# A change to a kernel

A Trainium2 kernel in raw Bass. Each change is traced through the code before it is run; then its result is given, and at the end why.

## The inputs

The reference program's inputs, by name, type and shape:

~~~text
x: float32 [2, 512, 128]
cond_1024: float32 [2, 128]
L0_cond_wi: float32 [128, 128]
L0_cond_ni: float32 [128]
L0_cond_wf: float32 [128, 128]
L0_cond_nf: float32 [128]
L0_cond_wg: float32 [128, 128]
L0_cond_ng: float32 [128]
L0_cond_wo: float32 [128, 128]
L0_cond_no_: float32 [128]
L0_cond_gn: float32 [128]
L0_cond_wm1: float32 [1024, 128]
L0_cond_nm1: float32 [128]
L0_cond_wm2: float32 [128, 512]
L0_cond_nm2: float32 [512]
L0_cond_wa0: float32 [128, 128]
L0_cond_na0: float32 [128]
L0_cond_wa1: float32 [1152, 128]
L0_cond_na1: float32 [128]
L0_cond_wa2: float32 [128, 576]
L0_cond_na2: float32 [576]
L0_cond_wa3: float32 [768, 128]
L0_cond_ba3: float32 [768]
L0_cond_na3: float32 [128]
L0_cond_wr: float32 [768]
L0_cond_wa4: float32 [768, 768]
L0_cond_ba4: float32 [768]
L0_cond_na4: float32 [768]
L1_cond_Wqkv: float32 [128, 384]
L1_cond_Wproj: float32 [128, 128]
L1_cond_bproj: float32 [128]
L1_cond_W1: float32 [128, 512]
L1_cond_b1: float32 [512]
L1_cond_W2: float32 [512, 128]
L1_cond_b2: float32 [128]
L1_cond_g1: float32 [128]
L1_cond_be1: float32 [128]
L1_cond_g2: float32 [128]
L1_cond_be2: float32 [128]
L1_cond_Wada: float32 [128, 768]
L1_cond_bada: float32 [768]
~~~

## The kernel

This version passes the check below. Parts that the changes do not touch are left out, as marked.

~~~python
from contextlib import ExitStack
import numpy as np
import concourse.bass as bass
import concourse.mybir as mybir
FP32 = mybir.dt.float32
BF16 = mybir.dt.bfloat16
ALU = mybir.AluOpType
ACT = mybir.ActivationFunctionType
AX = mybir.AxisListType
P = 128
B = 2
L = 512
D = 128
NT = L // P
H = 16
HD = D // H
MLP = 4 * D
# ... lines 18 to 20 left out
OC = OUT6 // P
MAGIC = 12582912.0
# ... lines 23 to 32 left out
MW, MW_N = _spans(("wi", D), ("wf", D), ("wg", D), ("wo", D), ("wm1", 2 * MLP), ("wm2", MLP))
LW, LW_N = _spans(("Wada", OUT6), ("Wqkv", 3 * D), ("Wproj", D), ("W1", MLP), ("W2", MLP))
CR, CR_N = _spans(("c", D), ("na0", D), ("na1", D), ("na2", ADAC * P), ("na3", D), ("ba3", OUT6),
                  ("wr", OUT6), ("na4", OUT6), ("sel", 2 * P))
BR, BR_N = _spans(("ni", D), ("nf", D), ("ng", D), ("gn", D), ("no", D), ("nm1", D), ("nm2", MLP),
                  ("ba4", OUT6))
# ... lines 39 to 44 stand in the diff
          "wg": D * D, "wo": D * D, "wm1": 2 * MLP * D, "wm2": D * MLP, "wa4": OUT6 * OUT6}
Q_PART = [0, 0, 1, 1, 0, 2]
K_PART = [0, 1, 0, 1, 2, 0]
SROWS = HD * len(Q_PART)
XROWS = SROWS + 3
ROWS = P // B
HG = 4
NG = H // HG
QK_SCALE = (HD ** -0.5, 1.0)
S_ITEMS = [(0, 0, 4), (1, 0, 2), (1, 2, 2)] + [(2, j, 1) for j in range(HG)] + [(3, j, 1) for j in range(HG)]
N_GROUPS = B * NG
def _rotation():
# ... lines 57 to 63 left out
    return {what: k for k, what in enumerate(order)}
NUMBER = _rotation()
S_BANKS = (4, 5, 7)
E_OLD = {2: 3, 4: 4}
E_NEW = {6: 0, 8: 1, 10: 2}
# ... lines 69 to 75 stand in the diff
    "pr_pe", "prod_ready", "pv_pe", "pv_ready", "qk_pe", "rest_ready", "s_pe", "s_used",
    "sg_ready", "silu_c", "st_pe", "stack_init", "stored", "uhT_pe", "uh_ready", "v_ones", "v_pe", "v_ready",
    "w1_pe", "w2_pe", "wm1_pe", "wm2_pe", "wsum_ready", "wtot_pe", "x2_ready", "xh_ready", "xhatT_pe",
    "xhat_ready", "xmT_ready", "y_ready"]
def build(nc, x, cond_w, wa4, cond_rows, main_w, l1_w, bcast_rows, cols, rows1, consts, out):
    with ExitStack() as ctx:
        def allocator(stack):
            return lambda name, shape, dt=FP32: stack.enter_context(nc.sbuf_tensor(name, shape, dt))
        ps = ctx.enter_context(nc.psum_tensor("ps", [P, 8 * 512], FP32))
        def bank(i, n=1):
            return ps[:, i * 512:(i + n) * 512]
        sb = allocator(ctx)
        k_f = sb("k_f", [P, KC_N])
        k_b = sb("k_b", [P, KC_N], BF16)
        ones = sb("ones", [P, P])
        mhalf = sb("mhalf", [P, 8])
        lw = sb("lw", [P, LW_N])
        ccol = sb("ccol", [P, CC_N])
        row1 = sb("row1", [1, R1_N])
        xs = sb("xs", [P, B * NT, D])
        xhat = sb("xhat", [P, B * NT, D])
        bnst = sb("bnst", [P, B * NT, 6])
        bnmv = sb("bnmv", [P, B * NT, 2])
        veps = sb("veps", [P, B * NT])
        rstd = sb("rstd", [P, B * NT])
        scT = sb("scT", [P, B])
        modc = sb("modc", [P, 4, B])
        gcol = sb("gcol", [P, 2, B])
        scol = sb("scol", [P, 2, B])
        wproj_g = sb("wproj_g", [P, B, D])
        bproj_g = sb("bproj_g", [1, B, D])
        w2_g = sb("w2_g", [P, B, MLP])
        b2_g = sb("b2_g", [1, B, D])
        xmT = [sb(f"xmT{b}", [P, L]) for b in range(B)]
        QS = [sb(f"QS{b}", [P, H, L], BF16) for b in range(B)]
# ... lines 111 to 118 left out
        mt = allocator(main)
        mwq = mt("mwq", [P, MW_N], BF16)
        brow = mt("brow", [P, BR_N])
        par = mt("par", [P, B, OUT6])
        ssq = [mt(f"ssq{b}", [P, 5, NT]) for b in range(B)]
        vms = [mt(f"vms{b}", [P, 5, NT]) for b in range(B)]
        rms = [mt(f"rms{b}", [P, 5, NT]) for b in range(B)]
        amax = [mt(f"amax{b}", [P, 3, NT]) for b in range(B)]
        guard = [mt(f"guard{b}", [P, NT]) for b in range(B)]
        stepq = [mt(f"stepq{b}", [P, 3, NT]) for b in range(B)]
        minv = [mt(f"minv{b}", [P, 3, NT]) for b in range(B)]
        dq = [mt(f"dq{b}", [P, 3, NT]) for b in range(B)]
        junk = mt("junk", [P, 2 * ADA])
        wsum = mt("wsum", [P, 16])
# ... lines 133 to 138 stand in the diff
        ct = allocator(cond)
        crow = ct("crow", [B, CR_N])
        cw = ct("cw", [P, CW_N])
        cwq = ct("cwq", [P, CW_N], BF16)
        w4 = ct("w4", [P, OC, OUT6])
        w4q = ct("w4q", [P, OC, OUT6], BF16)
# ... lines 145 to 148 left out
        cxq = ct("cxq", [P, OC, B], BF16)
        cs = ct("cs", [B, 6, 8])
        dq4 = ct("dq4", [P, B])
        mw = ct("mw", [P, MW_N])
# ... lines 153 to 170 left out
        PT = [sb("PT0", [P, 5, 1024])]
# ... lines 172 to 178 left out
        S = {n: ctx.enter_context(nc.semaphore(n)) for n in SEMAPHORES}
# ... lines 180 to 189 left out
        def tiles(b):
            return slice(b * NT, (b + 1) * NT)
# ... lines 192 to 210 left out
        RMS = 5
        block = ctx.enter_context(nc.Block())
        def stack_parts(queue, b, i):
            stack, parts, done = ((QS[b], Q_PART, q_stacked[b]), (KS[b], K_PART, k_stacked[b]))[i]
            for want in range(3):
                queue.wait_ge((S["part0"], S["part1"], S["part2"])[want], 2 * b + i + 1)
                for slot in [s for s, p in enumerate(parts) if p == want]:
                    first = b * ROWS + slot * HD
                    queue.dma_start(stack[first:first + HD, :, :], part[b][i][want][:, :]).then_inc(done, 16)
        @block.sync
        def _(sp):
            sp.dma_start(crow[:, :], cond_rows).then_inc(S["ld_rows"], 16)
            for i, name in enumerate(("wa0", "wa1", "wa2", "wa3")):
                sp.dma_start(cw[:, slice(*CW[name])], cond_w[:, slice(*CW[name])]).then_inc(ld_cw[i], 16)
                if i == 0:
                    sp.dma_start(k_f[:, :], consts).then_inc(S["ld_const"], 16)
                    sp.dma_start(ccol[:, :], cols).then_inc(S["ld_col"], 16)
            sp.dma_start(xs[:, :, :], x.rearrange("p (t d) -> p t d", d=D)).then_inc(S["ld_x"], 16)
# ... lines 229 to 233 left out
            sp.dma_start(mw[:, :], main_w).then_inc(S["ld_mainw"], 16)
            sp.dma_start(brow[:, :], bcast_rows.to_broadcast([P, BR_N])).then_inc(S["ld_bcast"], 16)
            sp.dma_start(row1[:, :], rows1).then_inc(S["ld_l1"], 16)
            sp.dma_start(lw[:, :], l1_w).then_inc(S["ld_l1"], 16)
            for b in range(B):
                sp.wait_ge(S["stack_init"], B)
# ... lines 240 to 246 left out
            for b in range(B):
                sp.wait_ge(S["y_ready"], b + 1)
                sp.dma_start(out[:, b * NT * D:(b + 1) * NT * D].rearrange("p (t d) -> p t d", d=D),
                             xs[:, tiles(b), :]).then_inc(S["stored"], 16)
            sp.wait_ge(S["stored"], 16 * B)
        @block.gpsimd
        def _(pool):
            nc.gpsimd.memset(ones[:, :], 1.0).then_inc(S["consts_set"], 1)
# ... lines 255 to 257 left out
            def root(r, v):
                return nc.gpsimd.tensor_tensor(r, v, mhalf[0:v.shape[0], 0:v.shape[-1]], ALU.pow)
            def low(dst, src, name):
                c = WCOL[name]
                nc.gpsimd.tensor_scalar(dst, src, whalf[:, 1, c:c + 1], None, ALU.is_lt).then_inc(S["low_ready"], 1)
            def c_root(n, k):
                pool.wait_ge(S["c_mean"], n + 1)
                root(cs_of(k, 2), cs_of(k, 1)).then_inc(S["c_root"], 1)
            c_root(0, 0)
            c_root(1, 1)
            pool.wait_ge(S["half_ready"], 2)
            for name in ("wa2", "wa3"):
                a, z = CW[name]
                low(cwq[:, a:z], cw[:, a:z], name)
# ... lines 272 to 318 stand in the diff
            def magnitudes(src, name, c=0):
                nc.scalar.activation(junk[:, 0:src.shape[-1]], src, ACT.Abs,
                                     accum_out=wsum[:, WCOL[name] + c:WCOL[name] + c + 1]
                                     ).then_inc(S["wsum_ready"], 1)
            act.wait_ge(S["ld_rows"], 16)
            nc.scalar.activation(cy[:, 0:D], crow_of("c"), ACT.Silu).then_inc(S["silu_c"], 1)
            act.wait_ge(S["ld_col"], 16)
            nc.scalar.activation(scT[:, :], ccol[:, slice(*CC["cT"])], ACT.Silu).then_inc(S["silu_c"], 1)
            act.wait_ge(S["silu_c"], 1)
            nc.scalar.activation(junk[0:B, 0:D], cy[:, 0:D], ACT.Square, accum_out=cs_of(0, 0)).then_inc(S["c_ssq"], 1)
            for i, name in enumerate(("wa0", "wa1", "wa2", "wa3")):
                act.wait_ge(ld_cw[i], 16)
                act.wait_ge(S["c_ssq"], 1)
                if i:
                    act.wait_ge(S["wsum_ready"], i)
                magnitudes(cw[:, slice(*CW[name])], name)
            act.wait_ge(S["c_row"], 1)
            act.wait_ge(S["wsum_ready"], 4)
# ... lines 337 to 339 left out
            for c in range(3):
                act.wait_ge(ld_w4[0], 16)
                act.wait_ge(S["wsum_ready"], 4 + c)
                magnitudes(w4[:, c, :], "wa4", c)
            act.wait_ge(S["c_mm"], 2)
            act.wait_ge(S["c_scale"], 2)
            nc.scalar.activation(cg[:, 0:ADA], bank(1, 3)[0:B, 0:ADA], ACT.Silu, scale=cs_of(1, 7)
                                 ).then_inc(S["c_gate"], 1)
            act.wait_ge(S["c_row"], 2)
            act.wait_ge(S["wsum_ready"], 7)
# ... lines 350 to 352 left out
            for c in range(3, OC):
                act.wait_ge(ld_w4[1], 16)
                act.wait_ge(S["wsum_ready"], 4 + c)
                magnitudes(w4[:, c, :], "wa4", c)
            act.wait_ge(S["c_row"], 3)
            act.wait_ge(S["wsum_ready"], 10)
# ... lines 359 to 372 stand in the diff
                                 ).then_inc(S["c_ssq"], 1)
            act.wait_ge(S["c_ssq"], 6)
            act.wait_ge(S["mod_pe"], 1)
            nc.scalar.activation(modraw[:, :], bank(4)[:, 16:16 + 4 * B], ACT.Copy).then_inc(S["mod_copied"], 1)
# ... lines 377 to 382 stand in the diff
                for t in ts:
                    old = ssqs[0] - (ring - 1 if width == D or ssqs[0] > 4 * B * NT else 0)
                    if old > 0:
                        act.wait_ge(S["m_ssq"], old)
                    at = ssqs[0] % ring * width
                    nc.scalar.activation(junk[:, at:at + width], src(t), ACT.Square,
                                         accum_out=ssq[b][:, stage, t:t + 1]).then_inc(S["m_ssq"], 1)
                    ssqs[0] += 1
            def to_columns(dst, src, n):
                act.wait_ge(S["m_tr"], n + 1)
                nc.scalar.activation(dst, src, ACT.Copy, bias=-MAGIC).then_inc(S["m_xq"], 1)
# ... lines 394 to 399 left out
            def gate(b, j, fn, done):
                act.wait_ge(S["m_mm"], 3 * b + j + 1)
                for t in range(NT):
                    ins = nc.scalar.activation(fg[b][:, j, t, :], bank(4 * b + (3, 0, 1)[j])[:, tok(t)], fn,
                                               scale=dq[b][:, j, t:t + 1])
# ... lines 405 to 409 left out
            for b in range(B):
                act.wait_ge(S["fT_pe"], b + 1)
                nc.scalar.activation(fT[b][:, :], bank(4 * b + 2), ACT.Copy).then_inc(S["fT_ready"], 1)
                gate(b, 2, ACT.Silu, S["g_ready"])
            for b in range(B):
                act.wait_ge(S["hrow_pe"], b + 1)
# ... lines 416 to 426 left out
            for t in range(NT + 1):
                for b in range(B):
                    if t < NT:
# ... lines 430 to 432 left out
                        nc.scalar.activation(sg[b][t % 2][:, :], bank(4 * b + 2 * (t % 2)), ACT.Silu,
                                             scale=dq[b][:, 0, t:t + 1]).then_inc(S["sg_ready"], 1)
                    if t >= 1:
                        act.wait_ge(S["prod_ready"], B * (t - 1) + b + 1)
                        squares(lambda t: prod[b][t % 2][:, :], b, 4, MLP, [t - 1])
            for b in range(B):
                act.wait_ge(S["uhT_pe"], b + 1)
                for c in range(MLP // P):
                    nc.scalar.activation(xh[b][:, c, :], bank(4 * b + c), ACT.Copy, bias=-MAGIC
# ... lines 442 to 448 stand in the diff
            for b in range(B):
                for i in range(2):
                    act.wait_ge(S["qk_pe"], 2 * b + i + 1)
                    nc.scalar.activation(part[b][i][0][:, :], bank(4 * b + 2 + i), ACT.Copy,
                                         scale=QK_SCALE[i]).then_inc(S["part0"], 1)
                for i in range(2):
                    act.wait_ge(S["rest_ready"], 2 * b + i + 1)
                    nc.scalar.activation(part[b][i][1][:, :], rest[b][i][:, :], ACT.Copy).then_inc(S["part1"], 1)
                act.wait_ge(S["v_pe"], b + 1)
                nc.scalar.activation(V1[b][:, :, :, 0:HD].rearrange("p t h d -> p (t h) d"),
                                     bank(4 * b).rearrange("p (n d) -> p n d", d=HD), ACT.Copy
# ... lines 460 to 471 left out
            for n in range(N_GROUPS + 3):
                if n >= 3:
# ... lines 474 to 476 left out
                    nc.scalar.activation(pvs[(n - 3) % 2][:, :], bank(6), ACT.Copy).then_inc(S["pv_ready"], 1)
# ... lines 478 to 481 left out
            for b in range(B):
                act.wait_ge(S["atT_pe"], b + 1)
                nc.scalar.activation(xmT[b][:, :], bank(4 * b), ACT.Copy).then_inc(S["atT_ready"], 1)
            for b in range(B):
                act.wait_ge(S["xhatT_pe"], B + b + 1)
                nc.scalar.activation(xmT[b][:, :], bank(4 * b + 2), ACT.Identity, bias=scol[:, 1, b:b + 1],
                                     scale=gcol[:, 1, b:b + 1]).then_inc(S["xmT_ready"], 1)
            for b in range(B):
                for c in range(MLP // P):
                    act.wait_ge(S["w1_pe"], 4 * b + c + 1)
                    nc.scalar.activation(hid[b][:, c * L:(c + 1) * L], bank(4 * b + (c + 3) % 4), ACT.Gelu,
                                         bias=ccol[:, CC["b1"][0] + c:CC["b1"][0] + c + 1]
                                         ).then_inc(S["gelu_ready"], 1)
        @block.vector
        def _(dve):
            seq = [0]
            def then(ins):
                seq[0] += 1
                ins.then_inc(S["dve_seq"], 1)
                dve.wait_ge(S["dve_seq"], seq[0])
            V = nc.vector
            def means(first, n, total, i):
# ... lines 504 to 511 stand in the diff
                                ).then_inc(S["half_ready"], 1)
                dve.wait_ge(S["half_ready"], i)
            def high(dst, src, name, lows):
                c = WCOL[name]
                if lows:
                    dve.wait_ge(S["low_ready"], lows)
                then(V.scalar_tensor_tensor(dst, src, whalf[:, 0, c:c + 1], dst, ALU.is_gt, ALU.subtract))
            def ternary(dst, src, name):
# ... lines 520 to 528 stand in the diff
                    seq[0] += 1
                dve.wait_ge(S["dve_seq"], seq[0])
                for t in ts:
                    V.bn_aggr(bnmv[:, t, :], bnst[:, t, :]).then_inc(S["dve_seq"], 1)
                    seq[0] += 1
                dve.wait_ge(S["dve_seq"], seq[0])
                V.tensor_scalar(veps[:, ts[0]:ts[-1] + 1], bnmv[:, ts[0]:ts[-1] + 1, 1], eps, None, ALU.add
                                ).then_inc(S["ln_var"], 1)
            def ln_apply(ts, n, done=None):
                dve.wait_ge(S["ln_root"], n)
                for t in ts:
                    ins = V.tensor_scalar(xhat[:, t, :], xs[:, t, :], bnmv[:, t, 0:1], rstd[:, t:t + 1],
                                          ALU.subtract, ALU.mult)
                    if done is not None and t == ts[-1]:
                        ins.then_inc(done, 1)
                    elif t == ts[-1]:
                        then(ins)
            def c_mean(k, n, i, eps):
                dve.wait_ge(S["c_ssq"], i)
                V.tensor_scalar(cs_of(k, 1), cs_of(k, 0), 1.0 / n, eps, ALU.mult, ALU.add).then_inc(S["c_mean"], 1)
            def c_quantise(k, i):
                n, chunks, _, w, _, _ = COND[k]
                then(V.tensor_reduce(cs_of(k, 3), cu[:, 0:n], AX.X, ALU.max, apply_absolute_value=True))
                dve.wait_ge(S["c_root"], i)
# ... lines 553 to 564 left out
            def c_columns(k):
                chunks = COND[k][1]
                dve.wait_ge(S["c_tr"], k + 1)
                V.tensor_scalar(cxq[:, 0:chunks, :].rearrange("p c b -> p (c b)"), bank(6)[:, 0:chunks * B],
                                MAGIC, None, ALU.subtract).then_inc(S["c_xq"], 1)
# ... lines 570 to 575 left out
            V.tensor_copy(k_b[:, :], k_f[:, :]).then_inc(S["masks_ready"], 1)
            means(0, 2, 1, 1)
            ternary(weights("wa0"), cw[:, slice(*CW["wa0"])], "wa0")
            c_scale(0)
            c_columns(0)
            ternary(weights("wa1"), cw[:, slice(*CW["wa1"])], "wa1")
# ... lines 582 to 584 left out
            then(V.tensor_tensor(cu[:, 0:D], cy[:, 0:D], crow_of("na1"), ALU.mult))
# ... lines 586 to 589 left out
            means(2, 2, 2, 2)
            a, z = CW["wa2"]
            high(cwq[:, a:z], cw[:, a:z], "wa2", 1)
# ... lines 593 to 595 left out
                                            cg[:, 0:ADA], ALU.mult, ALU.mult), 2)
            then(V.tensor_tensor(cu[:, 0:ADA], cy[:, 0:ADA], crow_of("na2", ADA), ALU.mult))
            c_mean(2, ADA, 3, 1e-8)
            c_quantise(2, 3)
# ... lines 600 to 605 stand in the diff
            then(V.tensor_tensor(cu[:, 0:D], cy[:, 0:D], crow_of("na3"), ALU.mult))
            c_mean(3, D, 4, 1e-8)
# ... lines 608 to 641 stand in the diff
                V.scalar_tensor_tensor(par[:, b, :], bank(2 * b, 2)[:, 0:OUT6], dq4[:, b:b + 1], brow_of("ba4"),
                                       ALU.mult, ALU.add).then_inc(S["par_ready"], 1)
                dve.wait_ge(S["par_ready"], b + 1)
            def modulate(b, i):
                then(V.scalar_tensor_tensor(mx[b][:, :, :], par_of(b, i + 1), 1.0, xhat[:, tiles(b), :],
                                            ALU.add, ALU.mult))
                V.tensor_tensor(mx[b][:, :, :], mx[b][:, :, :], par_of(b, i), ALU.add).then_inc(S["mx_ready"], 1)
            def m_mean(b, stage, width=D, eps=1e-8):
                dve.wait_ge(S["m_ssq"], (B * stage + b + 1) * NT if width == D else B * NT * (stage + 1) - (B - 1 - b))
                V.tensor_scalar(vms[b][:, stage, :], ssq[b][:, stage, :], 1.0 / width, eps, ALU.mult, ALU.add
                                ).then_inc(S["m_mean"], 1)
            def m_steps(b, stage, names):
                n = len(names)
                dve.wait_ge(S["m_root"], B * stage + b + 1)
                then(V.scalar_tensor_tensor(guard[b][:, :], vms[b][:, stage, :], CLIP / 127, rms[b][:, stage, :],
                                            ALU.mult, ALU.mult))
                then(V.scalar_tensor_tensor(stepq[b][:, 0:n, :], amax[b][:, 0:n, :], 1.0 / 127,
                                            guard[b][:, :].unsqueeze(1).to_broadcast([P, n, NT]),
                                            ALU.mult, ALU.max))
                then(V.reciprocal(minv[b][:, 0:n, :], stepq[b][:, 0:n, :]))
                for j, name in enumerate(names):
                    V.scalar_tensor_tensor(dq[b][:, j, :], stepq[b][:, j, :], mean_of(name), rms[b][:, stage, :],
                                           ALU.mult, ALU.mult)
            def m_quantise(b, j):
                for t in range(NT):
                    ins = V.tensor_scalar(u3[b][:, j, t, :], u3[b][:, j, t, :], minv[b][:, j, t:t + 1], MAGIC,
# ... lines 668 to 675 stand in the diff
                then(V.tensor_tensor(u3[b][:, :, :, :], mx[b][:, :, :].unsqueeze(1).to_broadcast([P, 3, NT, D]),
                                     brow[:, 0:3 * D].rearrange("p (j d) -> p j d", d=D).unsqueeze(2)
                                     .to_broadcast([P, 3, NT, D]), ALU.mult))
                m_mean(b, 0)
                then(V.tensor_reduce(amax[b][:, :, :], u3[b][:, :, :, :], AX.X, ALU.max, apply_absolute_value=True))
# ... lines 681 to 684 left out
            dve.wait_ge(S["mod_copied"], 2)
            then(V.tensor_tensor(modc[:, :, :], modraw[:, :].rearrange("p (i b) -> p i b", b=B),
                                 ccol[:, slice(*CC["bada"])].unsqueeze(2).to_broadcast([P, 4, B]), ALU.add))
            for i in range(2):
                g = ccol[:, CC["g"][0] + i:CC["g"][0] + i + 1]
# ... lines 690 to 707 stand in the diff
                V.scalar_tensor_tensor(orow[b][:, :, :], fg[b][:, 1, :, :], 1.0, fg[b][:, 0, :, :],
                                       ALU.subtract, ALU.mult).then_inc(S["ni_ready"], 1)
            for b in range(B):
                dve.wait_ge(S["fT_ready"], b + 1)
                dve.wait_ge(S["niT_pe"], b + 1)
                V.tensor_tensor_scan(hT[b][:, :], fT[b][:, :], bank(4 * b + 3), 0.0, ALU.mult, ALU.subtract
                                     ).then_inc(S["h_ready"], 1)
            for b in range(B):
                dve.wait_ge(S["g_ready"], b + 1)
                then(V.tensor_tensor(fg[b][:, 2, :, :], fg[b][:, 2, :, :], over_tiles(brow_of("gn")), ALU.mult))
                m_mean(b, 1, eps=1e-5)
            for b in range(B):
                dve.wait_ge(S["m_root"], B + b + 1)
                for t in range(NT):
                    ins = V.scalar_tensor_tensor(orow[b][:, t, :], bank(4 * b)[:, tok(t)], rms[b][:, 1, t:t + 1],
                                                 fg[b][:, 2, t, :], ALU.mult, ALU.mult)
                ins.then_inc(S["o_ready"], 1)
            for b in range(B):
                dve.wait_ge(S["o_ready"], b + 1)
                then(V.tensor_tensor(u3[b][:, 0, :, :], orow[b][:, :, :], over_tiles(brow_of("no")), ALU.mult))
                m_mean(b, 2)
                then(V.tensor_reduce(amax[b][:, 0, :], u3[b][:, 0, :, :], AX.X, ALU.max, apply_absolute_value=True))
# ... lines 730 to 732 left out
            def residual(b, src, i, done=None):
                then_n = [V.scalar_tensor_tensor(mx[b][:, t, :], src[:, tok(t)], dq[b][:, 0, t:t + 1],
                                                 par[:, b, i * D:(i + 1) * D], ALU.mult, ALU.mult)
                          for t in range(NT)]
                then(then_n[-1])
                ins = V.tensor_tensor(xs[:, tiles(b), :], xs[:, tiles(b), :], mx[b][:, :, :], ALU.add)
                if done is not None:
                    seq_wait(ins, done, b + 1)
                else:
                    then(ins)
            def seq_wait(ins, done, value):
                ins.then_inc(done, 1)
                dve.wait_ge(done, value)
            for b in range(B):
                dve.wait_ge(S["m_mm"], 6 + b + 1)
# ... lines 748 to 754 stand in the diff
                then(V.tensor_tensor(u3[b][:, 0, :, :], mx[b][:, :, :], over_tiles(brow_of("nm1")), ALU.mult))
                m_mean(b, 3)
                then(V.tensor_reduce(amax[b][:, 0, :], u3[b][:, 0, :, :], AX.X, ALU.max, apply_absolute_value=True))
            for b in range(B):
                m_steps(b, 3, ["wm1"])
                m_quantise(b, 0)
            for t in range(NT):
                for b in range(B):
# ... lines 763 to 768 left out
                    then(V.tensor_tensor(uh[b][:, t, :], prod[b][t % 2][:, :], brow_of("nm2"), ALU.mult))
                    then(V.tensor_reduce(amax[b][:, 0, t:t + 1], uh[b][:, t, :], AX.X, ALU.max,
                                         apply_absolute_value=True))
            for b in range(B):
                m_mean(b, 4, MLP)
            for b in range(B):
                m_steps(b, 4, ["wm2"])
                for t in range(NT):
                    V.tensor_scalar(uh[b][:, t, :], uh[b][:, t, :], minv[b][:, 0, t:t + 1], MAGIC,
                                    ALU.mult, ALU.add).then_inc(S["uh_ready"], 1)
            for b in range(B):
                dve.wait_ge(S["wm2_pe"], b + 1)
# ... lines 781 to 787 stand in the diff
                    V.scalar_tensor_tensor(rest[b][i][:, :], bank(4 * b + 2 + i), QK_SCALE[i], part[b][i][0][:, :],
                                           ALU.mult, ALU.subtract).then_inc(S["rest_ready"], 1)
                for i in range(2):
                    dve.wait_ge(S["part1"], 2 * b + i + 1)
                    V.tensor_tensor(part[b][i][2][:, :], rest[b][i][:, :], part[b][i][1][:, :], ALU.subtract
                                    ).then_inc(S["part2"], 1)
            def row_maxima(n, i):
# ... lines 795 to 798 left out
                V.tensor_reduce(negmax[n % 2][:, qt, h0:h0 + nh],
                                bank(S_BANKS[k % 3])[:, 0:nh * w].rearrange("p (h w) -> p h w", w=w),
                                AX.X, ALU.max, negate=True).then_inc(S["s_used"], 1)
            def split_maxima(n):
                nm, pt = negmax[n % 2], nmpart[n % 2]
                dve.wait_ge(S["s_used"], NUMBER[n, len(S_ITEMS) - 1] + 1)
                then(V.tensor_copy(pt[:, :, 0, :], nm[:, :, :]))
                then(V.tensor_tensor(nmrest[:, :, :], nm[:, :, :], pt[:, :, 0, :], ALU.subtract))
                then(V.tensor_copy(pt[:, :, 1, :], nmrest[:, :, :]))
                V.tensor_tensor(pt[:, :, 2, :], nmrest[:, :, :], pt[:, :, 1, :], ALU.subtract
# ... lines 809 to 816 left out
            def divide(n):
                b, g = divmod(n, NG)
                dve.wait_ge(S["at_pe"], n + 1)
                src = bank(6).rearrange("p (n w) -> p n w", w=32)
                then(V.reciprocal(rden[n % 2][:, :, :], src[:, :, HD:HD + 1]))
                V.tensor_tensor(attn[b][:, :, g * HG * HD:(g + 1) * HG * HD].rearrange("p t (h d) -> p t h d", d=HD),
                                src[:, :, 0:HD].rearrange("p (t h) d -> p t h d", h=HG),
                                rden[n % 2][:, :, :].rearrange("p (t h) d -> p t h d", h=HG)
                                .to_broadcast([P, NT, HG, HD]), ALU.mult).then_inc(S["attn_ready"], 1)
# ... lines 826 to 834 left out
                    split_maxima(n)
            for b in range(B):
                dve.wait_ge(S["pr_pe"], b + 1)
                then(V.tensor_tensor(xs[:, tiles(b), :], xs[:, tiles(b), :],
# ... lines 839 to 845 stand in the diff
                                bank(4 * b + 3).rearrange("p (t d) -> p t d", d=D), ALU.add
                                ).then_inc(S["y_ready"], 1)
        @block.tensor
        def _(pe):
            T = nc.tensor
            def totals(first, n, sums):
                pe.wait_ge(S["wsum_ready"], sums)
                bk = 4 if first == 4 else 7
                T.matmul(bank(bk)[:, first:first + n], ones[:, :], wsum[:, first:first + n], start=True, stop=True
                         ).then_inc(S["wtot_pe"], 1)
            def c_transpose(k):
                pe.wait_ge(S["c_q"], k + 1)
                for c in range(COND[k][1]):
                    ins = T.transpose(bank(6)[:, c * B:(c + 1) * B], cq[:, tok(c)], ident[0:B, 0:B])
                ins.then_inc(S["c_tr"], 1)
            def c_product(k):
                n, chunks, _, w, n_out, bk = COND[k]
                pe.wait_ge(S["c_xq"], k + 1)
                for a in range(0, n_out, 512):
                    z = min(a + 512, n_out)
                    for c in range(chunks):
                        ins = T.matmul(bank(bk + a // 512)[0:B, 0:z - a], cxq[:, c, :], weights(w, c)[:, a:z],
# ... lines 868 to 871 left out
            totals(0, 2, 2)
            c_transpose(0)
            c_product(0)
            totals(2, 2, 4)
            c_transpose(1)
# ... lines 877 to 889 stand in the diff
            a = LW["Wada"][0]
            for i, j in enumerate((0, 1, 3, 4)):
                ins = T.matmul(bank(4)[:, 16 + B * i:16 + B * (i + 1)], lw[:, a + j * D:a + (j + 1) * D], scT[:, :],
                               start=True, stop=True)
            ins.then_inc(S["mod_pe"], 1)
            g0 = R1["bgate"][0]
            for i, j in enumerate((2, 5)):
                for b in range(B):
                    dst = bank(5)[:, (2 * i + b) * D:(2 * i + b + 1) * D]
                    T.matmul(dst, scT[:, b:b + 1].to_broadcast([P, P]), lw[:, a + j * D:a + (j + 1) * D],
                             start=True, stop=False)
                    ins = T.matmul(dst, ones[0:1, :], row1[:, g0 + i * D:g0 + (i + 1) * D], start=False, stop=True)
            ins.then_inc(S["gate_pe"], 1)
            pe.wait_ge(S["c_scale"], 5)
            pe.wait_ge(S["c_q"], 5)
            pe.wait_ge(S["mod_copied"], 2)
            a = CR["sel"][0]
            for b in range(B):
                ins = T.matmul(bank(4)[:, b:b + 1], crow[:, a + b * P:a + (b + 1) * P], cs_of(4, 7),
# ... lines 909 to 912 left out
            for b in range(B):
                for a in range(0, OUT6, 512):
                    z = min(a + 512, OUT6)
                    for c in range(OC):
# ... lines 917 to 922 stand in the diff
                ins.then_inc(done, 1)
            def rows_product(b, dst, j, name, done):
                for t in range(NT):
                    ins = T.matmul(dst[:, tok(t)], xq3[b][:, j, tok(t)], weights(name), start=True, stop=True)
# ... lines 927 to 931 left out
            for b in range(B):
                for j, name in enumerate(("wi", "wf", "wg")):
# ... lines 934 to 942 left out
            for b in range(B):
                pe.wait_ge(S["h_ready"], b + 1)
# ... lines 945 to 977 left out
            for b in range(B):
                pe.wait_ge(S["xhat_ready"], b + 1)
# ... lines 980 to 1031 left out
            def values(n, kt):
# ... lines 1033 to 1037 left out
                for j in range(HG):
                    at = (0, L, 4096 + 2 * P * j, L + 3 * P)[kt] + (0 if kt == 2 else 1024 * j)
                    src = PT[n % 2][:, :, :].rearrange("p s n -> p (s n)")[:, at:at + L - kt * P]
                    ins = T.matmul(bank(6)[32 * j:32 * j + HD + 1, kt * P:L], V1[b][:, kt, g * HG + j, :], src,
# ... lines 1042 to 1056 left out
                        exp_slot(n - 1, E_NEW[i])
                    if i == 3 and n >= 3:
                        values_rows(n - 3)
                    if i in PV_AT and 2 <= n <= N_GROUPS + 1:
                        values(n - 2, PV_AT[i])
# ... lines 1062 to 1067 stand in the diff
                    T.matmul(bank(4 * b + 1)[:, tok(t)], xmT[b][:, tok(t)], wproj_g[:, b, :], start=True, stop=False)
                    ins = T.matmul(bank(4 * b + 1)[:, tok(t)], ones[0:1, :], bproj_g[:, b, :], start=False, stop=True)
                ins.then_inc(S["pr_pe"], 1)
            for b in range(B):
                pe.wait_ge(S["xhat_ready"], B + b + 1)
                to_columns(bank(4 * b + 2), lambda t: xhat[:, b * NT + t, :], S["xhatT_pe"])
            a = LW["W1"][0]
            for b in range(B):
                pe.wait_ge(S["xmT_ready"], B + b + 1)
                for c in range(MLP // P):
                    T.matmul(bank(4 * b + (c + 3) % 4), lw[:, a + c * P:a + (c + 1) * P], xmT[b][:, :],
                             start=True, stop=True).then_inc(S["w1_pe"], 1)
            for b in range(B):
                pe.wait_ge(S["gelu_ready"], 4 * (b + 1))
                for t in range(NT):
                    dst = bank(4 * b + 3)[:, tok(t)]
                    for c in range(MLP // P):
                        T.matmul(dst, hid[b][:, c * L + t * P:c * L + (t + 1) * P], w2_g[:, b, c * D:(c + 1) * D],
                                 start=(c == 0), stop=False)
                    ins = T.matmul(dst, ones[0:1, :], b2_g[:, b, :], start=False, stop=True)
# ... lines 1088 to 1135 left out
~~~

## The check

Each version is built for the chip and then run in the instruction-level simulator with its race detector on. The run must end, and the outputs must be finite and agree with the reference within bounds. A version can fail by a data race, a semaphore race, a deadlock, NaN or inf, wrong values, a read of memory that it has not written, or a refusal by the build. The simulator fills memory that was never written with NaN and refuses most reads of bytes that still belong to an earlier tile.

## Change 1, to the kernel above

~~~diff
--- before.py
+++ after.py
@@ -39,6 +39,8 @@
 CC, CC_N = _spans(("cT", B), ("g", 2), ("be", 2), ("b1", 4), ("bada", 4))
 R1, R1_N = _spans(("bproj", D), ("b2", D), ("bgate", 2 * D))
 KC, KC_N = _spans(("ident", P), ("maskQ", P), ("maskK", P), ("count", 16))
+W4_ROUND = (0, 1, 2)
+W4_STEPS = (3, 4, 5)
 MAIN = ["wi", "wf", "wg", "wo", "wm1", "wm2"]
 WCOL = {n: i for i, n in enumerate(["wa0", "wa1", "wa2", "wa3", "wi", "wf", "wg", "wo", "wm1", "wm2", "wa4"])}
 WCOUNT = {"wa0": D * D, "wa1": 2 * ADA * D, "wa2": D * ADA, "wa3": OUT6 * D, "wi": D * D, "wf": D * D,
@@ -69,7 +71,7 @@
 PV_AT = {5: 0, 7: 1, 9: 3, 10: 2}
 SEMAPHORES = ["atT_pe", "atT_ready", "at_pe", "attn_ready", "c_gate", "c_mean", "c_mm", "c_q", "c_root", "c_row",
     "c_scale", "c_ssq", "c_tr", "c_xq", "consts_set", "dq4_pe", "dve_seq", "fT_pe", "fT_ready", "f_ready",
-    "g_ready", "gate_pe", "gelu_ready", "h_ready", "half_ready", "low_ready", "mod_copied", "xhat_first", "hrow_pe", "i_ready", "ld_bcast", "ld_col",
+    "g_ready", "gate_pe", "gelu_ready", "h_ready", "half_ready", "low_ready", "mod_copied", "gated", "inv4_ready", "w4_magic", "w4_rounded", "hrow_pe", "i_ready", "ld_bcast", "ld_col",
     "ld_const", "ld_l1", "ld_mainw", "ld_rows", "ld_x", "ln_root", "ln_var", "m_mean", "m_mm", "m_q",
     "m_root", "m_ssq", "m_tr", "m_xq", "masks_ready", "mod_pe", "mod_ready", "mx_ready", "niT_pe",
     "ni_ready", "nm_ready", "o_ready", "p_ready", "par_ready", "part0", "part1", "part2",
@@ -133,6 +135,7 @@
         wmean = mt("wmean", [P, 16])
         whalf = mt("whalf", [P, 2, 16])
         wraw = mt("wraw", [P, 16])
+        winv4 = mt("winv4", [P, 1])
         modraw = mt("modraw", [P, 4 * B])
         gates = mt("gates", [P, 2, B, D])
         cond = ExitStack()
@@ -272,47 +275,58 @@
             c_root(2, 2)
             c_root(3, 3)
             pool.wait_ge(S["half_ready"], 3)
-            for c in range(OC):
-                if c == 4:
-                    c_root(4, RMS)
+            for c in W4_STEPS[:2]:
+                low(w4q[:, c, :], w4[:, c, :], "wa4")
+            c_root(4, RMS)
+            for c in W4_STEPS[2:]:
                 low(w4q[:, c, :], w4[:, c, :], "wa4")
             c_root(5, 4)
             pool.wait_ge(S["half_ready"], 4)
-            for i, name in enumerate(MAIN):
-                if i == 3:
-                    pool.wait_ge(S["ln_var"], 1)
-                    root(rstd[:, :], veps[:, :]).then_inc(S["ln_root"], 1)
-                    pool.wait_ge(S["ln_root"], 1)
-                    for t in range(B * NT):
-                        nc.gpsimd.tensor_scalar(xhat[:, t, :], xs[:, t, :], bnmv[:, t, 0:1], rstd[:, t:t + 1],
-                                                ALU.subtract, ALU.mult).then_inc(S["xhat_first"], 1)
+            for name in MAIN[:4]:
                 a, z = MW[name]
                 low(mwq[:, a:z], mw[:, a:z], name)
+            for b in range(B):
+                pool.wait_ge(S["ln_var"], b + 1)
+                root(rstd[:, tiles(b)], veps[:, tiles(b)]).then_inc(S["ln_root"], 1)
             for stage in range(3):
                 for b in range(B):
                     pool.wait_ge(S["m_mean"], B * stage + b + 1)
                     root(rms[b][:, stage, :], vms[b][:, stage, :]).then_inc(S["m_root"], 1)
-                if stage < B:
-                    nc.gpsimd.memset(QS[stage][:, :, :].bitcast(FP32), 0.0).then_inc(S["stack_init"], 1)
-            for b in range(B):
-                pool.wait_ge(S["ln_var"], 1 + b + 1)
+                if stage == 0:
+                    pool.wait_ge(S["mod_copied"], 2)
+                    for b in range(B):
+                        ga, gm = gates[:, 0, b, :], gates[:, 1, b, :]
+                        nc.gpsimd.tensor_tensor(wproj_g[:, b, :], lw[:, slice(*LW["Wproj"])], ga, ALU.mult
+                                                ).then_inc(S["gated"], 1)
+                        nc.gpsimd.tensor_tensor(bproj_g[:, b, :], row1[:, slice(*R1["bproj"])], ga[0:1, :], ALU.mult
+                                                ).then_inc(S["gated"], 1)
+                        nc.gpsimd.tensor_tensor(w2_g[:, b, :].rearrange("p (c n) -> p c n", n=D),
+                                                lw[:, slice(*LW["W2"])].rearrange("p (c n) -> p c n", n=D),
+                                                gm.unsqueeze(1).to_broadcast([P, MLP // P, D]), ALU.mult
+                                                ).then_inc(S["gated"], 1)
+                        nc.gpsimd.tensor_tensor(b2_g[:, b, :], row1[:, slice(*R1["b2"])], gm[0:1, :], ALU.mult
+                                                ).then_inc(S["gated"], 1)
+                if stage > 0:
+                    nc.gpsimd.memset(QS[stage - 1][:, :, :].bitcast(FP32), 0.0).then_inc(S["stack_init"], 1)
+            for b in range(B):
+                pool.wait_ge(S["ln_var"], B + b + 1)
                 root(rstd[:, tiles(b)], veps[:, tiles(b)]).then_inc(S["ln_root"], 1)
             for stage in range(3, 5):
                 for b in range(B):
                     pool.wait_ge(S["m_mean"], B * stage + b + 1)
                     root(rms[b][:, stage, :], vms[b][:, stage, :]).then_inc(S["m_root"], 1)
             for b in range(B):
-                pool.wait_ge(S["ln_var"], 3 + b + 1)
+                pool.wait_ge(S["ln_var"], 2 * B + b + 1)
                 root(rstd[:, tiles(b)], veps[:, tiles(b)]).then_inc(S["ln_root"], 1)
             pool.wait_ge(S["x2_ready"], B)
-            pool.wait_ge(S["ln_root"], 3 + B)
+            pool.wait_ge(S["ln_root"], 3 * B)
             for b in range(B):
                 nc.gpsimd.memset(KS[b][:, :, :].bitcast(FP32), BF16_ONES).then_inc(S["stack_init"], 1)
                 nc.gpsimd.memset(V1[b][:, :, :, HD:HD + 1], 1.0).then_inc(S["v_ones"], 1)
                 pool.wait_ge(S["stack_init"], B + b + 1)
                 stack_parts(pool, b, 1)
             for b in range(B):
-                pool.wait_ge(S["ln_var"], 5 + b + 1)
+                pool.wait_ge(S["ln_var"], 3 * B + b + 1)
                 root(rstd[:, tiles(b)], veps[:, tiles(b)]).then_inc(S["ln_root"], 1)
         @block.scalar
         def _(act):
@@ -359,14 +373,23 @@
             nc.scalar.activation(junk[0:B, 0:D], cy[:, 0:D], ACT.Square, accum_out=cs_of(3, 0)
                                  ).then_inc(S["c_ssq"], 1)
             act.wait_ge(S["c_ssq"], 4)
+            def round4(c):
+                nc.scalar.activation(w4[:, c, :], w4[:, c, :], ACT.Copy, bias=MAGIC, scale=winv4[:, 0:1]
+                                     ).then_inc(S["w4_magic"], 1)
+                act.wait_ge(S["w4_magic"], W4_ROUND.index(c) + 1)
+                nc.scalar.activation(w4q[:, c, :], w4[:, c, :], ACT.Copy, bias=-MAGIC).then_inc(S["w4_rounded"], 1)
+            act.wait_ge(S["inv4_ready"], 1)
+            round4(W4_ROUND[0])
+            round4(W4_ROUND[1])
             act.wait_ge(S["ld_mainw"], 16)
-            for i, name in enumerate(MAIN):
+            for i, name in enumerate(MAIN[:4]):
                 act.wait_ge(S["wsum_ready"], 10 + i)
                 magnitudes(mw[:, slice(*MW[name])], name)
             act.wait_ge(S["c_row"], 4)
-            act.wait_ge(S["wsum_ready"], 16)
+            act.wait_ge(S["wsum_ready"], 14)
             nc.scalar.activation(junk[0:B, 0:OUT6], cy[:, :], ACT.Square, accum_out=cs_of(RMS, 0)
                                  ).then_inc(S["c_ssq"], 1)
+            round4(W4_ROUND[2])
             act.wait_ge(S["c_row"], 5)
             act.wait_ge(S["c_ssq"], 5)
             nc.scalar.activation(junk[0:B, 0:OUT6], cg[:, :], ACT.Square, accum_out=cs_of(4, 0)
@@ -377,6 +400,10 @@
             act.wait_ge(S["gate_pe"], 1)
             nc.scalar.activation(gates[:, :, :, :].rearrange("p i b d -> p (i b d)"), bank(5), ACT.Copy
                                  ).then_inc(S["mod_copied"], 1)
+            for i in range(4, 6):
+                act.wait_ge(S["wsum_ready"], 10 + i)
+                magnitudes(mw[:, slice(*MW[MAIN[i]])], MAIN[i])
+            act.wait_ge(S["wsum_ready"], 16)
             ssqs = [0]
             def squares(src, b, stage, width=D, ts=range(NT)):
                 ring = 4 if width == D else 2
@@ -442,7 +469,7 @@
                                          ).then_inc(S["xh_ready"], 1)
             for b in range(B):
                 act.wait_ge(S["xhatT_pe"], b + 1)
-                act.wait_ge(S["mod_ready"], 1)
+                act.wait_ge(S["mod_ready"], 2)
                 nc.scalar.activation(xmT[b][:, :], bank(4 * b + 1), ACT.Identity, bias=scol[:, 0, b:b + 1],
                                      scale=gcol[:, 0, b:b + 1]).then_inc(S["xmT_ready"], 1)
             act.wait_ge(S["x2_ready"], B)
@@ -504,8 +531,10 @@
                 cols = slice(first, first + n)
                 a = KC["count"][0]
                 dve.wait_ge(S["wtot_pe"], total)
-                then(V.tensor_tensor(wraw[:, cols], bank(4 if first == 4 else 7)[:, cols],
-                                     k_f[:, a + first:a + first + n], ALU.mult))
+                if first == 10:
+                    then(V.tensor_reduce(wraw[:, cols], bank(7)[:, 10:10 + OC], AX.X, ALU.add))
+                src = wraw if first == 10 else bank(4 if first == 4 else 7)
+                then(V.tensor_tensor(wraw[:, cols], src[:, cols], k_f[:, a + first:a + first + n], ALU.mult))
                 V.tensor_scalar(wmean[:, cols], wraw[:, cols], CLIP, None, ALU.max)
                 V.tensor_scalar(whalf[:, 0, cols], wraw[:, cols], CLIP, 0.5, ALU.max, ALU.mult)
                 V.tensor_scalar(whalf[:, 1, cols], wraw[:, cols], CLIP, -0.5, ALU.max, ALU.mult
@@ -520,9 +549,11 @@
                 c = WCOL[name]
                 then(V.tensor_scalar(dst, src, whalf[:, 1, c:c + 1], None, ALU.is_lt))
                 high(dst, src, name, 0)
-            def main_high(i):
-                a, z = MW[MAIN[i]]
-                high(mwq[:, a:z], mw[:, a:z], MAIN[i], 2 + OC + i + 1)
+            def clip4(c):
+                dve.wait_ge(S["w4_rounded"], W4_ROUND.index(c) + 1)
+                then(V.tensor_scalar(w4q[:, c, :], w4q[:, c, :], -1.0, 1.0, ALU.max, ALU.min))
+            def high4(c):
+                high(w4q[:, c, :], w4[:, c, :], "wa4", 2 + W4_STEPS.index(c) + 1)
             def ln_stats(ts, eps):
                 for t in ts:
                     V.bn_stats(bnst[:, t, :], xs[:, t, :]).then_inc(S["dve_seq"], 1)
@@ -600,6 +631,8 @@
             c_scale(2)
             c_columns(2)
             high(weights("wa3"), cw[:, slice(*CW["wa3"])], "wa3", 2)
+            means(10, 1, 3, 3)
+            V.reciprocal(winv4[:, :], wmean[:, 10:11]).then_inc(S["inv4_ready"], 1)
             dve.wait_ge(S["c_mm"], 3)
             dve.wait_ge(S["c_scale"], 3)
             row_done(V.tensor_scalar(cy[:, 0:D], bank(0)[0:B, 0:D], cs_of(2, 7), None, ALU.mult), 3)
@@ -608,34 +641,36 @@
             c_quantise(3, 4)
             c_scale(3)
             c_columns(3)
-            means(10, 1, 3, 3)
-            for c in range(2):
-                high(w4q[:, c, :], w4[:, c, :], "wa4", 2 + c + 1)
+            high4(3)
             dve.wait_ge(S["c_mm"], 4)
             dve.wait_ge(S["c_scale"], 4)
             V.scalar_tensor_tensor(cy[:, :], bank(1, 2)[0:B, 0:OUT6], cs_of(3, 7), crow_of("ba3"),
                                    ALU.mult, ALU.add).then_inc(S["c_row"], 1)
-            high(w4q[:, 2, :], w4[:, 2, :], "wa4", 2 + 3)
+            clip4(0)
             c_mean(RMS, OUT6, 5, 1e-6)
-            high(w4q[:, 3, :], w4[:, 3, :], "wa4", 2 + 4)
+            clip4(1)
+            means(4, 4, 4, 4)
             dve.wait_ge(S["c_root"], 5)
             V.scalar_tensor_tensor(cg[:, :], cy[:, :], cs_of(RMS, 2), crow_of("wr"), ALU.mult, ALU.mult
                                    ).then_inc(S["c_row"], 1)
             dve.wait_ge(S["c_row"], 5)
             then(V.tensor_tensor(cu[:, :], cg[:, :], crow_of("na4"), ALU.mult))
-            means(4, 6, 4, 4)
             c_mean(4, OUT6, 6, 1e-8)
             c_quantise(4, 6)
             c_scale(4)
-            for c in range(4, OC):
-                high(w4q[:, c, :], w4[:, c, :], "wa4", 2 + c + 1)
+            clip4(2)
+            high4(4)
+            high4(5)
             c_columns(4)
             dve.wait_ge(S["ld_x"], 16)
-            ln_stats(list(range(B * NT)), 1e-6)
-            for i in range(3):
-                main_high(i)
+            for b in range(B):
+                ln_stats(list(range(b * NT, b * NT + NT)), 1e-6)
+            for i in range(4):
+                a, z = MW[MAIN[i]]
+                high(mwq[:, a:z], mw[:, a:z], MAIN[i], 2 + len(W4_STEPS) + i + 1)
             dve.wait_ge(S["dq4_pe"], 1)
             then(V.tensor_copy(dq4[:, :], bank(4)[:, 0:B]))
+            ln_apply(list(range(NT)), 1)
             dve.wait_ge(S["ld_bcast"], 16)
             def parameters(b):
                 dve.wait_ge(S["c_mm"], 5 + b)
@@ -668,8 +703,9 @@
                                           ALU.mult, ALU.add)
                 ins.then_inc(S["m_q"], 1)
             for b in range(B):
+                if b:
+                    ln_apply(list(range(b * NT, b * NT + NT)), b + 1)
                 parameters(b)
-                dve.wait_ge(S["xhat_first"], NT * (b + 1))
                 modulate(b, 0)
             for b in range(B):
                 dve.wait_ge(S["mx_ready"], b + 1)
@@ -690,18 +726,11 @@
                 be = ccol[:, CC["be"][0] + i:CC["be"][0] + i + 1]
                 V.tensor_scalar(gcol[:, i, :], modc[:, 2 * i + 1, :], 1.0, g, ALU.add, ALU.mult)
                 then(V.tensor_scalar(scol[:, i, :], modc[:, 2 * i + 1, :], 1.0, be, ALU.add, ALU.mult))
-                then(V.tensor_tensor(scol[:, i, :], scol[:, i, :], modc[:, 2 * i, :], ALU.add))
-            for b in range(B):
-                ga, gm = gates[:, 0, b, :], gates[:, 1, b, :]
-                V.tensor_tensor(wproj_g[:, b, :], lw[:, slice(*LW["Wproj"])], ga, ALU.mult)
-                V.tensor_tensor(bproj_g[:, b, :], row1[:, slice(*R1["bproj"])], ga[0:1, :], ALU.mult)
-                V.tensor_tensor(w2_g[:, b, :].rearrange("p (c n) -> p c n", n=D),
-                                lw[:, slice(*LW["W2"])].rearrange("p (c n) -> p c n", n=D),
-                                gm.unsqueeze(1).to_broadcast([P, MLP // P, D]), ALU.mult)
-                ins = V.tensor_tensor(b2_g[:, b, :], row1[:, slice(*R1["b2"])], gm[0:1, :], ALU.mult)
-            ins.then_inc(S["mod_ready"], 1)
-            for i in range(3, 6):
-                main_high(i)
+                V.tensor_tensor(scol[:, i, :], scol[:, i, :], modc[:, 2 * i, :], ALU.add).then_inc(S["mod_ready"], 1)
+            means(8, 2, 5, 5)
+            for name in MAIN[4:]:
+                a, z = MW[name]
+                ternary(mwq[:, a:z], mw[:, a:z], name)
             for b in range(B):
                 dve.wait_ge(S["f_ready"], b + 1)
                 dve.wait_ge(S["i_ready"], b + 1)
@@ -748,7 +777,7 @@
                 residual(b, bank(4 * b + 2), 2)
                 ln_stats(list(range(b * NT, b * NT + NT)), 1e-6)
             for b in range(B):
-                ln_apply(list(range(b * NT, b * NT + NT)), 1 + b + 1)
+                ln_apply(list(range(b * NT, b * NT + NT)), B + b + 1)
                 modulate(b, 3)
             for b in range(B):
                 dve.wait_ge(S["mx_ready"], B + b + 1)
@@ -781,7 +810,7 @@
                 residual(b, bank(4 * b), 5, S["x2_ready"])
                 ln_stats(list(range(b * NT, b * NT + NT)), 1e-5)
             for b in range(B):
-                ln_apply(list(range(b * NT, b * NT + NT)), 3 + b + 1, S["xhat_ready"])
+                ln_apply(list(range(b * NT, b * NT + NT)), 2 * B + b + 1, S["xhat_ready"])
             for b in range(B):
                 for i in range(2):
                     dve.wait_ge(S["part0"], 2 * b + i + 1)
@@ -839,7 +868,7 @@
                                      bank(4 * b + 1).rearrange("p (t d) -> p t d", d=D), ALU.add))
                 ln_stats(list(range(b * NT, b * NT + NT)), 1e-5)
             for b in range(B):
-                ln_apply(list(range(b * NT, b * NT + NT)), 5 + b + 1, S["xhat_ready"])
+                ln_apply(list(range(b * NT, b * NT + NT)), 3 * B + b + 1, S["xhat_ready"])
             for b in range(B):
                 dve.wait_ge(S["w2_pe"], b + 1)
                 V.tensor_tensor(xs[:, tiles(b), :], xs[:, tiles(b), :],
@@ -877,13 +906,10 @@
             c_product(1)
             c_transpose(2)
             c_product(2)
+            totals(10, OC, 10)
             c_transpose(3)
             c_product(3)
-            pe.wait_ge(S["wsum_ready"], 10)
-            for c in range(OC):
-                ins = T.matmul(bank(7)[:, 10:11], ones[:, :], wsum[:, 10 + c:11 + c], start=(c == 0), stop=(c == OC - 1))
-            ins.then_inc(S["wtot_pe"], 1)
-            totals(4, 6, 16)
+            totals(4, 4, 14)
             pe.wait_ge(S["ld_l1"], 32)
             pe.wait_ge(S["silu_c"], 2)
             pe.wait_ge(S["half_ready"], 4)
@@ -917,6 +943,7 @@
                         ins = T.matmul(bank(2 * b + a // 512)[:, 0:z - a], cxq[:, c, b:b + 1].to_broadcast([P, P]),
                                        w4q[:, c, a:z], start=(c == 0), stop=(c == OC - 1))
                 ins.then_inc(S["c_mm"], 1)
+            totals(8, 2, 16)
             def to_columns(dst, src, done):
                 for t in range(NT):
                     ins = T.transpose(dst[:, tok(t)], src(t), ident)
@@ -1062,6 +1089,7 @@
             for b in range(B):
                 pe.wait_ge(S["attn_ready"], B * NG)
                 to_columns(bank(4 * b), lambda t: attn[b][:, t, :], S["atT_pe"])
+            pe.wait_ge(S["gated"], 4 * B)
             for b in range(B):
                 pe.wait_ge(S["atT_ready"], b + 1)
                 for t in range(NT):
~~~

### Trace

1. Hunks in order.
 - Constants `W4_ROUND` and `W4_STEPS` split the six chunks of `wa4`.
 - Semaphores: `xhat_first` goes; `gated`, `inv4_ready`, `w4_magic`, `w4_rounded` come. `winv4` [P,1] is added.
 - Pool: lows only for chunks 3, 4, 5 and `MAIN[:4]`; roots per batch for the first layer norm; the gated projections move here from DVE.
 - ACT: `round4` on chunks 0, 1, 2; magnitudes of `wm1`, `wm2` move after the gates copy; `mod_ready` wait becomes 2.
 - DVE: `means` for `wa4` reduces six columns of bank 7; means become (10,1,3,3), (4,4,4,4), (8,2,5,5); `clip4` and `high4`; `ln_apply` for the first norm; `ternary` for `wm1`, `wm2`; layer-norm counts shift.
 - PE: `totals(10, OC, 10)`, `totals(4, 4, 14)`, `totals(8, 2, 16)`, and a wait on `gated`.

2. Counts of `wsum_ready`: four from `wa0..wa3`, six from `wa4` give 10, four from `MAIN[:4]` give 14, two give 16. ACT waits 10, 11, 12, 13, then 14 before the Square into `junk`, then 14 and 15 for i=4, 5, then 16. They agree with the three new totals. `wtot_pe` reaches 1, 2, 3, 4, 5 in PE order: `totals(0,2)`, `totals(2,2)`, `totals(10,OC)`, `totals(4,4)`, `totals(8,2)`. The DVE totals 1 to 5 match, and so do the `half_ready` targets.

3. `totals(10, 6, 10)` writes `bank(7)[:, 10:16]` from `wsum[:, 10:16]`, which has 16 columns. DVE's `tensor_reduce` to [P,1] takes `bank(7)[:, 10:10 + OC]`, waits through `then`, and multiplies `wraw` in place. Does this PE write meet the earlier read of bank 7 by `means(2, 2, 2, 2)`? PE first passes `c_transpose(2)`, which waits `c_q` 3, and DVE quantises k=2 after those means. Ordered.

4. Can this stage deadlock? DVE at `means(10,...)` needs 10 sums. ACT makes the last three of them behind `c_row` 2, and only then waits `c_row` 3, which DVE gives afterwards. `inv4_ready` is raised before `row_done(..., 3)`. ACT then does `round4(0)`, `round4(1)`, four magnitudes, waits `c_row` 4, and posts `c_ssq` 5. DVE before `c_row` 4 needs only `high4(3)`, that is `low_ready` 3; Pool's first chunk low supplies it after `half_ready` 3. DVE's `c_mean(RMS, ..., 5, ...)` then gets `c_ssq` 5, and Pool's `c_root(4, RMS)` stands behind two lows only. `means(4,4,4,4)` needs `wsum` 14, posted before ACT waits `c_row` 4. `round4(2)` has no unmet wait. The chain moves.

5. `round4` arithmetic: `w*inv + MAGIC` rounds to an integer, `-MAGIC` recovers it, and `clip4` bounds it to ±1. At one half, round-to-even gives 0, as `is_gt` does. `w4[:, c, :]` was read earlier by ACT's own magnitudes, with `wsum_ready` 10 waited. Pool and DVE use chunks 3 to 5 of `w4` only. `w4_magic` separates the two activations. PE reads `w4q` behind `c_xq` 5, which follows `clip4(2)` and `high4(5)`.

6. `low_ready`: 2, then 3 chunks to 5, then four names to 9. DVE waits `2 + 3 + i + 1`, which is 6, 7, 8, 9. `ln_var` now gives 1, 2 | 3, 4 | 5, 6 | 7, 8. Pool waits b+1, B+b+1, 2B+b+1, 3B+b+1, and `ln_apply` uses the same numbers. Consistent.

7. Pool's gated products read `gates`, `lw`, `row1`. `mod_copied` 2 follows `gate_pe`, and PE had waited `ld_l1` 32, so the loads are covered. Operands are in SBUF, so Pool may read them. Eight increments meet `pe.wait_ge(S["gated"], 4 * B)`. `mod_ready` is raised at i=0 and i=1, and ACT waits 2. Covered.

8. Are late reads of `mw` safe, since it lives in the `cond` stack? The earlier `main_high(3..5)` read it at the same DVE position, after `u3` was written and while ACT could write `fg`. ACT's late magnitudes come before `squares`. The layout lines are left out; no new overlap is visible.

9. Now bank 7 for `totals(8, 2, 16)`. `bk = 4 if first == 4 else 7`, so PE writes `bank(7)[:, 8:10]` right after the `c_mm` 5 and 6 products. The earlier DVE read of columns 10:16 ended before `half_ready` 4, which PE waited for, so the write itself is safe. The reader is `means(8, 2, 5, 5)`, which sits far down the DVE stream: after `parameters`, `modulate`, the `u3` products, the quantisation, `modc`, and the `scol` loop.

10. What does PE write to bank 7 meanwhile? ACT's `gate` reads `bank(4 * b + (3, 0, 1)[j])` after `m_mm` `3 * b + j + 1`. For b=1, j=0 that is bank 7, so the `wi` product of batch 1 fills all 512 columns of bank 7, columns 8:10 included. PE issues it after `totals(8, 2, 16)`.

11. Does anything hold that product until DVE has read the sums? By its data it needs `xq3`, made by ACT after `m_tr`, after DVE's `m_q` for (b=1, j=0). On DVE, `m_quantise` stands before `means(8,...)`. So its inputs are ready before the read, and no data edge runs from the read to the product. The increment that closes this read, `half_ready` 5, is waited only by DVE in the printed lines; PE's printed wait is `half_ready` 4. `mod_ready` is raised before the read.

12. Could a later DVE semaphore order it? The next ones are `ni_ready` and `h_ready`. `ni_ready` of batch 1 needs `i_ready`, made by ACT from this bank 7 product. Batch 0's `ni_ready` would order it only if PE finished batch 0's transposes before batch 1's products. Lines 927 to 931 and 934 to 942 are left out, but a wait aimed at this new read would need a diff line, and there is none.

13. Effect: PE can write bank 7 while DVE reads columns 8:10, or before. The Trainium skill's PSUM page says different engines in one bank × quadrant must be kept apart by semaphores, since hardware does not arbitrate. If PE gets ahead, `wmean` and `whalf` of `wm1`, `wm2` come from product values, so the numbers would be wrong too. The race is met first.

14. Other places: banks 4 and 5 are released by `mod_copied` 2 and `dq4`. `means(4,4,4,4)` reads bank 4 before `half_ready` 4, ahead of PE's `mod` matmuls. `ternary` writes `mwq` before any MLP product.

15. Weighing: counts, deadlock, operands and rounding close. The open fault is the read of `bank(7)[:, 8:10]`, unordered against PE's batch-1 `wi` product. The forecast is a data race on PSUM, with wrong values as the lesser alternative. The remaining doubt lies in the omitted PE lines.

Verdict before the run: it fails with a data race (chance of passing: 9 in 100).

### Result

The version failed with a data race.

~~~text
PsumBankConflict: PSUM bank conflict (core 0): DVE READ(ps) and the earlier PE WRITE(ps) both use PSUM bank 7, partitions 0-31, and nothing orders them: the earlier instruction is PE instruction #108 and engine DVE is only synchronized with PE instructions through #68.
Prior Instruction I-1755 :  PE Matmult out=[dt.float32@ps_set+3968:[[4096, 128], [1, 128]]] in=[dt.bfloat16@mwq_set:[[2048, 128], [1, 128]], dt.bfloat16@xq31_set+384:[[1536, 128], [1, 128]]] start_tensor_calc=True stop_tensor_calc=True tile_size=(128, 128) tile_position=(0, 0)  update:S[m_mm]++1
Current Instruction I-947 : DVE TensorTensor wait:S[wtot_pe]>=5 out=[dt.float32@wraw_set+8:[[16, 128], [1, 2]]] in=[dt.float32@ps_set+3592:[[4096, 128], [1, 2]], dt.float32@k_f_set+392:[[400, 128], [1, 2]]] op=AluOpType.mult  update:S[dve_seq]++1
~~~

## Trying a fix

Steps 9 to 13 found it: PE #108, the `wi` product of batch 1, against DVE's `wtot_pe` 5 read at bank 7 columns 8:10. The read must precede `m_q`; moving `means(8, 2, 5, 5)` before quantisation uses the chain already there and keeps the late `ternary`.

~~~diff
--- before.py
+++ after.py
@@ -708,4 +708,5 @@
                 parameters(b)
                 modulate(b, 0)
+            means(8, 2, 5, 5)
             for b in range(B):
                 dve.wait_ge(S["mx_ready"], b + 1)
@@ -728,5 +729,4 @@
                 then(V.tensor_scalar(scol[:, i, :], modc[:, 2 * i + 1, :], 1.0, be, ALU.add, ALU.mult))
                 V.tensor_tensor(scol[:, i, :], scol[:, i, :], modc[:, 2 * i, :], ALU.add).then_inc(S["mod_ready"], 1)
-            means(8, 2, 5, 5)
             for name in MAIN[4:]:
                 a, z = MW[name]
~~~

The read now finishes before any `m_q`, which likely gates PE's transposes and so its bank 7 product. No cycle is added: `wtot_pe` 5 needs `c_mm` products and ACT's sixteen sums, none of which waits for DVE's later work. Counts stay as they were. A second fault may show around Pool's gated products or the late reads of `mw`, since the first run stopped before proving them; passing is still likelier. Chance of passing: 77 in 100.

The patched version passed the check.

The patched version passes: the simulator finds the read ordered and no second fault. It was not run on a chip. The patch cures the fault. The printed lines show that the moved read precedes every call of `m_quantise`, and so every `m_q`; that PE's transposes wait for `m_q` rests on left-out lines and is inferred. DVE now waits for `wtot_pe` 5 before the `u3` products. The try's "must precede `m_q`" is too strict: with the read left where change 1 put it, a PE wait for `half_ready` 5 ahead of the `wi`, `wf`, `wg` loop would likely also be enough (not run).

## Why change 1 failed

The deciding rule, from the message and the Trainium skill's PSUM page, is that two engines on one bank × quadrant must be ordered, whichever columns they use. Before the change `means(4, 6, 4, 4)` read these sums from bank 4 ahead of `half_ready` 4, for which PE waits. By that page a chip is exposed to a collision error, and an early product would also replace the sums (not run).

The trace in hindsight. Steps 10 and 11 decided it: the `wi` product of batch 1 takes bank 7, and no edge leads from the late read to it.

Step 4 is false in "DVE before `c_row` 4 needs only `high4(3)`": DVE also waits there for `c_ssq` 4, `c_root` 4, `c_tr` 4, `c_mm` 4 and `c_scale` 4. Its conclusion of no deadlock does not rest on that word, and the patched version ran to its end.

Step 5's PE wait for `c_xq` 5, step 11's place of `m_quantise` and step 12's source of `i_ready` rest on left-out lines; step 8 rests on an unseen layout. The first result settles the doubt of steps 12 and 15: the omitted PE lines hold no wait that orders the pair. The pass of the patched version, which keeps the late reads of `mw`, agrees with step 8.

To carry over. When a change moves a PSUM read later on its engine, or puts its data in another bank, list the accesses of other engines to that bank and quadrant, whichever columns they use, and check that a wait, or a chain of waits, orders each of them with the read.
